# A change to a kernel

A Trainium2 kernel in raw Bass. Each change is traced through the code before it is run; then its result is given, and at the end why.

## The inputs

From the reference program:

~~~python
kernel_name = 'mk_lm_tower_d1_tok_ids256_r4_76e77f'
~~~

The reference program's inputs, by name, type and shape:

~~~text
x: int32 [32, 256]
L0_tok_emb: float32 [64, 128]
L0_tok_pos: float32 [8, 128]
L0_tok_lw1: float32 [128, 256]
L0_tok_lb1: float32 [256]
L0_tok_lw2: float32 [256, 128]
L0_tok_lb2: float32 [128]
L0_tok_lln_g: float32 [128]
L0_tok_lln_b: float32 [128]
L0_tok_pool_w: float32 [128, 128]
L0_tok_pool_b: float32 [128]
L0_tok_msg_w1: float32 [256, 128]
L0_tok_msg_b1: float32 [128]
L0_tok_msg_w2: float32 [128, 128]
L0_tok_msg_b2: float32 [128]
L0_tok_upd_w1: float32 [256, 128]
L0_tok_upd_b1: float32 [128]
L0_tok_upd_w2: float32 [128, 128]
L0_tok_upd_b2: float32 [128]
L0_tok_mln_g: float32 [128]
L0_tok_mln_b: float32 [128]
L0_tok_bc_w: float32 [128, 128]
L0_tok_bc_b: float32 [128]
L0_tok_fln_g: float32 [128]
L0_tok_fln_b: float32 [128]
L0_tok_head_w: float32 [128, 64]
L0_attn_w_qkv: float32 [64, 192]
L0_attn_w_proj: float32 [64, 64]
L0_attn_b_proj: float32 [64]
L0_attn_slopes: float32 [8]
L0_ffn_Wr: float32 [64, 8]
L0_ffn_W1s: float32 [64, 256]
L0_ffn_b1s: float32 [256]
L0_ffn_W2s: float32 [256, 64]
L0_ffn_b2s: float32 [64]
L0_ffn_W1p: float32 [8, 64, 256]
L0_ffn_b1p: float32 [8, 256]
L0_ffn_W2p: float32 [8, 256, 64]
L0_ffn_b2p: float32 [8, 64]
~~~

## The kernel

This version passes the check below. Parts that the changes do not touch are left out, as marked.

~~~python
from contextlib import ExitStack
import concourse.bass as bass
from concourse import mybir
from concourse.alu_op_type import AluOpType as ALU
ACT = mybir.ActivationFunctionType
F32 = mybir.dt.float32
F16 = mybir.dt.float16
BF16 = mybir.dt.bfloat16
I32 = mybir.dt.int32
AX_X = mybir.AxisListType.X
P = 128
VOCAB, POS, DT, ROUNDS, WIN = 64, 8, 128, 3, 4
NB, SEQ = 32, 256
CPB = SEQ // POS
NCHUNK = NB * CPB
HALF = NCHUNK // 2
HB = HALF // CPB
D, H, DH = 64, 8, 8
CH = 128
# ... lines 20 to 25 stand in the diff
NQ = NCHUNK // P
QT = P * POS
TAB = DT + D
TABP = TAB + DT
C_ID, C_CEN, C_DIFF, C_CAUS, C_II, C_BLK = 0, 128, 256, 384, 512, 576
C_THR, C_LOW, C_COL, C_INV, C_NEGC, C_END = 640, 648, 712, 720, 752, 880
W_Q, W_K, W_V, W_KC, W_QC, W_P, W_R, W_END = 0, 256, 512, 576, 640, 704, 768, 776
T_L1, T_L2, T_MA, T_MB, T_M2, T_UA, T_UB, T_U2 = 0, 256, 512, 640, 768, 896, 1024, 1152
T_PW, T_BC, T_BCT, T_HW, T_END = 1280, 1408, 1536, 1664, 1728
(B_L1, B_L2, B_LG, B_LB, B_PB, B_M1, B_M2, B_U1, B_MG, B_MB, B_BC, B_FG, B_FB, B_END) = (
    0, 2, 3, 4, 5, 6, 7, 8, 9, 10, 11, 12, 13, 14)
class Steps:
    def __init__(self, eng, sem):
        self.eng, self.sem, self.origin, self.k = eng, sem, 0, 0
    def step(self, ins):
        ins.then_inc(self.sem, 1)
        self.k += 1
    def settle(self):
        self.eng.wait_ge(self.sem, self.origin + self.k)
# ... lines 45 to 51 left out
def build(nc, ids, emb, pos, consts, towerw, towerb, updb2, attnw, bproj, slopes, w1, b1, w2, b2, out):
    mask_rows = nc.dram_tensor("mask_rows", [NQ, E * POS, P], F32).ap()
    out_v = out.rearrange("b (j c) d -> (b j) (c d)", c=POS)
    with ExitStack() as ctx:
        def sb(name, shape, dt=F32):
            return ctx.enter_context(nc.sbuf_tensor(name, shape, dt))
        PS = ctx.enter_context(nc.psum_tensor("PS", [P, 8, 512], F32))
        BANK_A, BANK_T, BANK_Q, BANK_O = 4, 5, 6, 7
        cst = sb("cst", [P, C_END])
        ident = cst[:, C_ID:C_ID + P]
        identb = sb("identb", [P, P], BF16)
        identh = sb("identh", [P, P], F16)
        pair_sum = sb("pair_sum", [P, D], F16)
        tw = sb("tw", [P, T_END])
        tb = sb("tb", [P, B_END])
        updb2_bc = sb("updb2_bc", [P, DT])
# ... lines 68 to 82 left out
        onehot = slab2[:, :].bitcast(BF16).rearrange("p (c n) -> p c n", c=POS)
        embt = sb("embt", [P, DT])
        postab = sb("postab", [P, 4, DT])
        htab = sb("htab", [P, 4, DT])
        table = sb("table", [P, POS, TABP], BF16)
        table3 = sb("table3", [P, POS, TABP], BF16)
        bcparts = sb("bcparts", [P, 3, NQ, TAB], BF16)
        rt = sb("rt", [P, TAB])
        bx = sb("bx", [P, TAB])
# ... lines 92 to 94 left out
        hT = sb("hT", [P, 2, HALF])
        slab = sb("slab", [P, 10240])
        w1_raw = slab[:, 10240 - NT1 * P:10240]
        pre = slab[:, 0:2 * (WIN + 1) * HALF].rearrange("p (f d n) -> p f d n", f=2, d=WIN + 1)
        slab3 = sb("slab3", [P, 12 * HALF])
        def part3(k, n, dt=F32):
            x = slab3[:, k * HALF:(k + n) * HALF]
            return x if dt is F32 else x.bitcast(dt)
        lnT, g1 = part3(0, 1), part3(1, 2).rearrange("p (f n) -> p f n", f=2)
        xt = part3(3, 1).rearrange("p (t n) -> p t n", t=4)
# ... lines 105 to 117 stand in the diff
        gring = slab[:, 0:GR * QT].rearrange("p (s n) -> p s n", s=GR)
        mb = slab[:, GR * QT:GR * QT + 4 * QT].rearrange("p (s n) -> p s n", s=4)
        h_res = sb("h_res", [P, NQ * POS * D])
        xs1 = sb("xs1", [P, QT], F16)
# ... lines 122 to 127 left out
        q32 = slab[:, 4 * QT:5 * QT].bitcast(F16).rearrange("p (g n) -> p g n", g=2)
        k32 = slab[:, 5 * QT:6 * QT].bitcast(F16).rearrange("p (g n) -> p g n", g=2)
        qk_hi = sb("qk_hi", [P, 4, 512], F16)
        vx = sb("vx", [P, POS, 2, 160])
        vdec = sb("vdec", [P, 4, D])
        ktok = sb("ktok", [P, 4, D])
        sbd = sb("sbd", [P, 4, D])
        qdec = sb("qdec", [P, 4, CH])
        probs = slab[:, 0:4 * QT].rearrange("p (s j n) -> p s j n", s=2, j=4)
        decay = sb("decay", [P, 4, 2, CH])
# ... lines 138 to 146 stand in the diff
        rw = sb("rw", [P, POS, E])
        rge = part3(6, 1).rearrange("p (c e j) -> p c e j", c=POS, e=E)
# ... lines 149 to 154 stand in the diff
        y_hi = slab2[:, 2 * QT:5 * QT // 2].bitcast(F16)
        y_lo = slab2[:, 5 * QT // 2:3 * QT].bitcast(F16)
        obuf = sb("obuf", [P, POS * D])
        SEMS = {}
        def s(name):
            if name not in SEMS:
                SEMS[name] = ctx.enter_context(nc.semaphore(name))
            return SEMS[name]
        block = ctx.enter_context(nc.Block())
        @block.sync
# ... lines 165 to 173 stand in the diff
                if k >= 2:
                    sp.wait_ge(s("onehot_ready"), k - 1)
                sp.dma_start(ids_stage[:, k % 2, :],
                             ids[2 * k * NCHUNK:2 * (k + 1) * NCHUNK].partition_broadcast(P)
                             ).then_inc(s(f"ld_ids{k}"), 16)
            sp.dma_start(updb2_bc[:, :], updb2.partition_broadcast(P)).then_inc(s("ld_rows"), 16)
            sp.dma_start(bproj_bc[:, :], bproj.partition_broadcast(P)).then_inc(s("ld_rows"), 16)
            sp.dma_start(w2_sb[:, :, :], w2.rearrange("p (t n) -> p t n", t=NT1)).then_inc(s("ld_ffn"), 16)
            sp.dma_start(b1_sb[:, :], b1).then_inc(s("ld_ffn"), 16)
            sp.dma_start(b2_sb[:, :], b2).then_inc(s("ld_ffn"), 16)
            with sp.Fori(0, NQ) as q:
                sp.wait_ge(s("mT_ready"), q + 1)
                sp.dma_start(mask_rows[bass.ds(q, 1)].rearrange("q r p -> (q r) p"), mT[:, :]
                             ).then_inc(s("m_stored"), 16)
            def load_masks(q, free):
                sp.wait_ge(s("m_stored"), q * 16 + 16)
                for pr in range(E // 2):
                    if free is not None:
                        sp.wait_ge(s("m_used"), free + pr)
                    for k in range(2):
                        e = 2 * pr + k
                        sp.dma_start(
                            mb[64 * k:64 * k + 64, pr:pr + 1, :],
                            mask_rows[bass.ds(q, 1), e * POS:(e + 1) * POS, :].rearrange("q r p -> q (r p)")
                            .partition_broadcast(64)).then_inc(s(f"m_loaded{pr}"), 16)
            sp.wait_ge(s("w1_ready"), 1)
            load_masks(0, None)
            with sp.Fori(1, NQ) as q:
                load_masks(q, q * 4 - 3)
            sp.wait_ge(s("out_done"), 16 * NQ)
        @block.tensor
        def _(pe):
            def mm(o, lhsT, rhs, start=True, stop=True):
                return nc.tensor.matmul(o, lhsT, rhs, start=start, stop=stop, skip_group_check=True)
            pe.wait_ge(s("xt_ready"), 4)
            for k in range(4):
                i = nc.tensor.transpose(PS[:, 0, k * P:(k + 1) * P], xt[:, k, :], ident)
# ... lines 211 to 213 left out
            for f in range(2):
                mm(PS[:, 1 + f, :], tw[:, T_L1 + f * P:T_L1 + (f + 1) * P], lnT[:, :]).then_inc(s("mlp1"), 1)
            for f in range(2):
                pe.wait_ge(s("g1_ready"), f + 1)
                mm(PS[:, 3, :], tw[:, T_L2 + f * P:T_L2 + (f + 1) * P], g1[:, f, :], start=f == 0, stop=False)
            for k in range(4):
                i = mm(PS[:, 3, k * P:(k + 1) * P], htab[:, k, :], ident, start=False, stop=True)
            i.then_inc(s("mlp2"), 1)
# ... lines 222 to 277 stand in the diff
                    pe.wait_ge(s("a_ucopy"), q * 4 + pair - 1)
                elif free is not None:
                    pe.wait_ge(s(free[0]), free[1])
                for c in (2 * pair, 2 * pair + 1):
                    o = PS[:, bank, (c % 2) * TAB:(c % 2 + 1) * TAB]
                    oh = onehot[:, c:c + 1, bass.ds(q * P, P)]
                    for part in range(3):
                        mm(o, identb[:, :], bcparts[:, part:part + 1, bass.ds(q, 1), :], start=part == 0, stop=False)
                    mm(o, oh, table[:, c, 0:TAB], start=False, stop=False)
                    i = mm(o, oh, table3[:, c, 0:TAB], start=False, stop=True)
# ... lines 288 to 308 left out
            def c_mask_transpose(q):
                pe.wait_ge(s("m_ready"), q + 1)
                nc.tensor.transpose(PS[:, BANK_T, 0:P], mtok[:, :], ident).then_inc(s("m_T"), 1)
# ... lines 312 to 423 left out
            pe.wait_ge(s("bc_ready"), 1)
            for pair in range(4):
                a_rows(0, pair, None)
            for pair in range(4):
# ... lines 428 to 434 stand in the diff
            b_chunk_queries(0)
            quad(0, True, True, False)
            with pe.Fori(1, NQ - 2) as q:
                quad(q, True, True, True)
# ... lines 439 to 517 left out
        def _(act):
            def a(o, i, f=ACT.Identity, **kw):
                return nc.scalar.activation(o, i, f, **kw)
            act.dma_start(cst[:, :], consts).then_inc(s("ld_cst"), 16)
            act.dma_start(slope_bc[:, :], slopes.partition_broadcast(P)).then_inc(s("ld_slope"), 16)
# ... lines 523 to 527 left out
            for j in range(4):
                for g in range(2):
                    a(decay[:, j, g, :], cst[:, C_DIFF:C_DIFF + P], ACT.Exp,
                      scale=neg_slope[:, 4 * g + j:4 * g + j + 1]).then_inc(s("decay_raw"), 1)
            a(kdec[:, :], slope_row[:, :, :], ACT.Exp, scale=cst[:, C_COL + 4:C_COL + 5]).then_inc(s("kdec_ready"), 1)
            a(dec[:, :], cst[0:D, C_NEGC:C_NEGC + CH], ACT.Exp, scale=slope_col[:, :]).then_inc(s("dec_raw"), 1)
            act.wait_ge(s("ld_tow"), 32)
            act.wait_ge(s("xtT"), 1)
            a(lnT[:, :], PS[:, 0, :], bias=tb[:, B_LB:B_LB + 1], scale=tb[:, B_LG:B_LG + 1]).then_inc(s("lnT_ready"), 1)
            for f in range(2):
                act.wait_ge(s("mlp1"), f + 1)
                a(g1[:, f, :], PS[:, 1 + f, :], ACT.Gelu, bias=tb[:, B_L1 + f:B_L1 + f + 1]).then_inc(s("g1_ready"), 1)
            act.wait_ge(s("mlp2"), 1)
            a(locd[:, :, :, :], PS[:, 3, :].rearrange("p (c o v) -> p c o v", o=1, v=VOCAB)
              .broadcast_to([P, POS, 2, VOCAB]), bias=tb[:, B_L2:B_L2 + 1]).then_inc(s("loc_ready"), 1)
# ... lines 543 to 581 stand in the diff
                    if c2 == 0 and (not isinstance(q, int) or q > 0):
                        act.wait_ge(s("a_u_used"), q)
                    src = PS[:, BANK_A if c2 % 2 == 0 else BANK_Q, 0:2 * TAB].rearrange("p (c n) -> p c n", c=2)[:, :, DT:TAB]
                    a(u_sb[:, 2 * c2:2 * c2 + 2, :], src, ACT.Copy).then_inc(s("a_ucopy"), 1)
            def a_high(q):
# ... lines 587 to 589 left out
                a(xhl[:, :, 0:D], xn[:, :, :], ACT.Copy).then_inc(s("a_hi"), 1)
            def a_evacuate(q):
# ... lines 592 to 595 left out
                a(xs1[:, :].rearrange("p (n c) -> p c n", c=POS), psT16.rearrange("p (c n) -> p c n", c=POS),
                  ACT.Copy).then_inc(s("xs1_ready"), 1)
            def c_high(q):
# ... lines 599 to 601 left out
                a(xhl2[:, :, 0:D], xn2[:, :, :], ACT.Copy).then_inc(s("c_hi"), 1)
            def c_evacuate(q):
                act.wait_ge(s("c_T"), q + 1)
                a(xs2[:, bass.ds(q * QT, QT)], psT16, ACT.Copy).then_inc(s("xs2_ready"), 1)
            def c_exp(q):
                act.wait_ge(s("r_log"), q + 1)
                a(rexp[:, :, :], rlog[:, :, :], ACT.Exp, scale=1.0 / SW).then_inc(s("r_exp"), 1)
            def c_mask_copy(q):
# ... lines 610 to 612 left out
                a(mT[:, :], PS[0:D, BANK_T, 0:P], ACT.Copy).then_inc(s("mT_ready"), 1)
            def b_high(q, uses):
                for u in uses:
# ... lines 616 to 618 left out
                    a(qk_hi[:, u % 4, :], PS[:, u % 4, :], ACT.Copy).then_inc(s("qk_hi_ready"), 1)
            def b_value_copies(q):
# ... lines 621 to 624 left out
                for g in range(2):
                    a(vx[:, :, g, :].rearrange("p n (j w) -> p n j w", w=40)[:, :, :, 0:DH], pv[:, :, g, :, :],
                      ACT.Copy).then_inc(s("vx_ready"), 1)
                act.wait_ge(s("ktok_mm"), q + 1)
                a(ktok[:, :, :], PS[:, BANK_A, 0:4 * D].rearrange("p (b n) -> p b n", b=4), ACT.Copy
# ... lines 630 to 676 left out
            def y_high(q):
# ... lines 678 to 680 left out
                a(y_hi[:, :], yacc[:, :], ACT.Copy).then_inc(s("yhi_ready"), 1)
# ... lines 682 to 684 left out
            def gelu(q, t):
# ... lines 686 to 688 left out
                a(gring[:, t % GR, :], PS[:, 2 * (t % 2):2 * (t % 2) + 2, :], ACT.Gelu,
                  bias=b1_sb[:, t:t + 1], scale=1.0 / SW).then_inc(s("gelu_done"), 1)
# ... lines 691 to 714 left out
        def _(dve):
            v = nc.vector
            ch = Steps(dve, s("dve_step"))
            tt = v.tensor_tensor
            def stats_tail(n, key, width):
                e, x = st[key], stx[key]
                ch.step(tt(x[:, 0, 0:n], e[:, 0:n, 1], e[:, 0:n, 4], ALU.subtract))
                ch.step(tt(x[:, 1, 0:n], e[:, 0:n, 2], e[:, 0:n, 5], ALU.add))
                ch.step(tt(x[:, 2, 0:n], e[:, 0:n, 1], e[:, 0:n, 4], ALU.add))
                ch.settle()
                ch.step(tt(x[:, 3, 0:n], x[:, 0, 0:n], x[:, 0, 0:n], ALU.mult))
                ch.step(v.tensor_scalar(x[:, 5, 0:n], x[:, 2, 0:n], 0.5, None, ALU.mult))
                ch.settle()
                ch.step(v.scalar_tensor_tensor(x[:, 0, 0:n], x[:, 3, 0:n], width / 4.0, x[:, 1, 0:n],
                                               ALU.mult, ALU.add))
                ch.settle()
                v.tensor_scalar(x[:, 4, 0:n], x[:, 0, 0:n], 1.0 / width, EPS, ALU.mult, ALU.add
                                ).then_inc(s("stats_" + key), 1)
            dve.wait_ge(s("ld_cst"), 16)
            v.tensor_copy(identb[:, :], ident).then_inc(s("identb_ready"), 1)
            v.tensor_copy(identh[:, :], ident).then_inc(s("identb_ready"), 1)
            dve.wait_ge(s("ld_slope"), 32)
            v.tensor_copy(slope_row[:, :, :], slope_bc[:, :].rearrange("p (h o) -> p h o", o=1)
                          .broadcast_to([P, H, DH])).then_inc(s("slope_ready"), 1)
# ... lines 739 to 750 stand in the diff
            for k in range(4):
                ch.step(v.bn_stats(st["t"][:, k, :], htab[:, k, :]))
            ch.settle()
            stats_tail(4, "t", DT)
            dve.wait_ge(s("rstd_t"), 1)
            for k in range(4):
                v.tensor_scalar(xt[:, k, :], htab[:, k, :], stx["t"][:, 5, k:k + 1], rstd["t"][:, k:k + 1],
                                ALU.subtract, ALU.mult).then_inc(s("xt_ready"), 1)
            dve.wait_ge(s("ld_tow"), 32)
            ch.step(v.tensor_copy(fb_bc[:, :], tb[:, B_FB:B_FB + 1].broadcast_to([P, P])))
            ch.step(v.tensor_copy(bx[:, 0:DT], tw[:, T_BC:T_BC + DT]))
            ch.settle()
            v.tensor_scalar(gh[:, :], tw[:, T_HW:T_HW + D], tb[:, B_FG:B_FG + 1], None, ALU.mult
                            ).then_inc(s("gh_ready"), 1)
            for k in range(4):
                dve.wait_ge(s(f"ld_ids{k}"), 16)
                v.tensor_scalar(onehot[:, 2 * k:2 * k + 2, :], ids_stage[:, k % 2, :],
                                cst[:, C_COL:C_COL + 1], None, ALU.is_equal).then_inc(s("onehot_ready"), 1)
            dve.wait_ge(s("loc_ready"), 1)
            v.tensor_scalar(locdb[:, :, :, :], locd[:, :, :, :], tb[:, B_BC:B_BC + 1], None, ALU.add
                            ).then_inc(s("locb_ready"), 1)
            for c in range(POS):
                dve.wait_ge(s("tab_hi"), c + 1)
# ... lines 774 to 784 stand in the diff
               ).then_inc(s("decay_ready"), 1)
# ... lines 786 to 839 stand in the diff
            def a_stats(q, pairs):
                for c2 in pairs:
                    dve.wait_ge(s("a_mm"), q * 4 + c2 + 1)
                    for c in (2 * c2, 2 * c2 + 1):
                        bank = BANK_A if c2 % 2 == 0 else BANK_Q
                        i = v.bn_stats(st["f"][:, c, :], PS[:, bank, (c % 2) * TAB:(c % 2) * TAB + DT])
                        if c % 2 == 0:
                            ch.step(i)
                    i.then_inc(s("a_stat"), 1)
                if pairs[-1] == 3:
# ... lines 850 to 852 left out
                    stats_tail(8, "f", DT)
            def a_hidden_stats(q):
                dve.wait_ge(s("a_h"), q + 1)
                for c in (1, 2, 3, 4, 5, 6, 7, 0):
                    ch.step(v.bn_stats(st["a"][:, c, :], h_res[:, bass.ds(q * POS * D + c * D, D)]))
                ch.settle()
                stats_tail(8, "a", D)
            def c_stats(q):
                if not isinstance(q, int) or q >= 0:
                    dve.wait_ge(s("h2_done"), q + 1)
                for c in (1, 2, 3, 4, 5, 6, 7, 0):
                    ch.step(v.bn_stats(st["c"][:, c, :], h_res[:, bass.ds(q * POS * D + c * D, D)]))
                ch.settle()
                stats_tail(8, "c", D)
            def c_logits(q):
                dve.wait_ge(s("r_mm"), q + 1)
                ps = PS[:, BANK_T, 0:POS * E].rearrange("p (c e) -> p c e", c=POS)
                ch.step(v.tensor_reduce(rmax[:, 0, :], ps, op=ALU.max, axis=AX_X))
                ch.settle()
                tt(rlog[:, :, :], ps, bc_d(rmax[:, 0, :], E), ALU.subtract).then_inc(s("r_log"), 1)
            def c_top2(q):
                dve.wait_ge(s("r_exp"), q + 1)
                ch.step(v.tensor_reduce(rmax[:, 1, :], rexp[:, :, :], op=ALU.add, axis=AX_X))
                ch.settle()
                ch.step(v.reciprocal(rmax[:, 2, :], rmax[:, 1, :]))
                ch.settle()
                ch.step(tt(rw[:, :, :], rexp[:, :, :], bc_d(rmax[:, 2, :], E), ALU.mult))
                ch.settle()
                wj = rw[:, :, :].rearrange("p c (o j) -> p c o j", o=1).broadcast_to([P, POS, E, E])
                we = rw[:, :, :].rearrange("p c (e o) -> p c e o", o=1).broadcast_to([P, POS, E, E])
                tt(rge[:, :, :, :], wj, we, ALU.is_ge).then_inc(s("r_ge"), 1)
            def c_top2_rest(q):
                dve.wait_ge(s("r_df"), q + 1)
                ch.step(v.tensor_reduce(rank[:, :, :], rdf[:, :, :, :], op=ALU.add, axis=AX_X))
                ch.settle()
                thr = cst[:, C_THR:C_THR + E].rearrange("p (o n) -> p o n", o=1).broadcast_to([P, POS, E])
# ... lines 889 to 898 left out
                tt(mtok[:, 0:POS * E].rearrange("p (e c) -> p c e", e=E), rw[:, :, :], bc_d(rmax[:, 3, :], E),
                   ALU.mult).then_inc(s("m_ready"), 1)
# ... lines 901 to 910 left out
            def b_decayed_values(q):
# ... lines 912 to 915 left out
                tt(vdec[:, :, :], pv, kdec[:, :].rearrange("p (o n) -> p o n", o=1).broadcast_to([P, 4, D]),
                   ALU.mult).then_inc(s("vdec_ready"), 1)
# ... lines 918 to 924 left out
            def b_masked_state(q):
                dve.wait_ge(s("kv_mm"), q + 1)
                tt(sbd[0:D, :, :], PS[0:D, BANK_A, 256:512].rearrange("p (b n) -> p b n", b=4),
                   cst[0:D, C_BLK:C_BLK + D].rearrange("p (o n) -> p o n", o=1).broadcast_to([D, 4, D]), ALU.mult
                   ).then_inc(s("sbd_ready"), 1)
            def b_mask(q, n):
                b = n // 2
                for j in (2 * (n % 2), 2 * (n % 2) + 1):
# ... lines 933 to 935 left out
                    tt(probs[:, b % 2, j, :].rearrange("p (a n) -> p a n", a=2),
                       PS[:, j, :].rearrange("p (a n) -> p a n", a=2),
                       decay[:, j, :, :].rearrange("p (o g) c -> p o (g c)", o=1).broadcast_to([P, 2, 2 * CH]),
                       ALU.mult).then_inc(s("mask_done"), 1)
            def b_output_low(q):
                for k in range(2):
# ... lines 942 to 944 left out
                    tt(lo, PS[64 * k:64 * k + 64, BANK_O, :].rearrange("p (b n) -> p b n", b=4), hi, ALU.subtract
                       ).then_inc(s("olo_ready"), 1)
            def b_residual(q):
# ... lines 948 to 950 left out
                v.scalar_tensor_tensor(hq, PS[:, BANK_O, :], SW ** -2, hq, ALU.mult, ALU.add
                                       ).then_inc(s("h2_done"), 1)
            def quad(q, has_n, has_a, has_c):
# ... lines 954 to 965 left out
                if has_a:
                    a_hidden_stats(q + 2)
# ... lines 968 to 972 left out
                if has_n:
                    b_split(q + 1, (4, 5, 6, 7))
                    b_decayed_values(q + 1)
                b_residual(q)
# ... lines 977 to 984 stand in the diff
            b_decayed_queries(0)
            a_hidden_stats(1)
            quad(0, True, True, False)
            with dve.Fori(1, NQ - 2) as q:
# ... lines 989 to 997 left out
            def use_unit(q, unit):
                acc = PS[:, BANK_Q - 2 * (unit % 2):BANK_Q + 2 - 2 * (unit % 2), :]
                dve.wait_ge(s("l2_done"), q * 9 + 2 * unit + 1)
                y2 = yacc[:, :].rearrange("p (k n) -> p k n", k=2)
                if unit == 0:
                    if not isinstance(q, int) or q > 0:
                        dve.wait_ge(s("ylo_ready"), q)
                    v.tensor_scalar(y2, acc, b2_sb[:, 0:1], None, ALU.add).then_inc(s("y_used"), 1)
# ... lines 1006 to 1008 left out
                v.scalar_tensor_tensor(ytmp[:, :].rearrange("p (k n) -> p k n", k=2), acc, b2_sb[:, unit:unit + 1],
                                       mb[:, pr, :].rearrange("p (k n) -> p k n", k=2), ALU.add, ALU.mult
                                       ).then_inc(s("y_used"), 1)
                dve.wait_ge(s("y_used"), q * 5 + unit + 1)
                tt(yacc[:, :], yacc[:, :], ytmp[:, :], ALU.add).then_inc(s("m_used"), 1)
                dve.wait_ge(s("m_used"), q * 4 + unit)
            def y_low(q):
# ... lines 1016 to 1018 left out
                tt(y_lo[:, :], yacc[:, :], y_hi[:, :], ALU.subtract).then_inc(s("ylo_ready"), 1)
            def finish(q):
# ... lines 1021 to 1023 left out
                tt(obuf[:, :], PS[:, BANK_Q, :], h_res[:, bass.ds(q * POS * D, POS * D)], ALU.add).then_inc(s("f_used"), 1)
# ... lines 1025 to 1037 left out
            y_low(NQ - 1)
            finish(NQ - 1)
        @block.gpsimd
        def _(pool):
            g = nc.gpsimd
# ... lines 1043 to 1048 stand in the diff
                                ).then_inc(s("rstd_" + key), 1)
            power("t", 1, 4)
            def split(raw, hi, lo, ready):
                chp.step(g.tensor_scalar(raw, raw, SW, 0.0, ALU.mult, ALU.add))
                chp.settle()
                chp.step(g.tensor_copy(hi, raw))
                chp.settle()
# ... lines 1056 to 1065 stand in the diff
                return x.rearrange("p (o n) -> p o n", o=1).broadcast_to([P, POS, D])
            def h_rows(q):
                return h_res[:, bass.ds(q * POS * D, POS * D)].rearrange("p (c n) -> p c n", c=POS)
            def a_hidden(q):
                power("f", q + 1)
                pool.wait_ge(s("rstd_f"), q + 1)
                pool.wait_ge(s("a_ucopy"), q * 4 + 4)
                g.tensor_tensor(xn[:, :, :], u_sb[:, :, :], bc_d(rstd["f"][:, :], D), ALU.mult
                                ).then_inc(s("a_u_used"), 1)
                pool.wait_ge(s("a_u_used"), q + 1)
                g.tensor_tensor(h_rows(q), xn[:, :, :], bc_row(hb[:, :]), ALU.add).then_inc(s("a_h"), 1)
            def normalize(q, key, x, x_hl):
                power(key, q + 1)
                chp.step(g.tensor_tensor(x[:, :, :], h_rows(q), bc_d(stx[key][:, 5, :], D), ALU.subtract))
                chp.settle()
                pool.wait_ge(s("rstd_" + key), q + 1)
                g.tensor_tensor(x[:, :, :], x[:, :, :], bc_d(rstd[key][:, :], D), ALU.mult
                                ).then_inc(s(key + "_xn"), 1)
                if key == "a":
                    g.tensor_tensor(h_rows(q), h_rows(q), bc_row(bproj_bc[:, :]), ALU.add).then_inc(s("h_bias"), 1)
                pool.wait_ge(s(key + "_xn"), q + 1)
                pool.wait_ge(s(key + "_hi"), q + 1)
                g.tensor_tensor(x_hl[:, :, D:2 * D], x[:, :, :], x_hl[:, :, 0:D], ALU.subtract
                                ).then_inc(s(key + "_lo"), 1)
            def c_ranks(q):
                low = cst[:, C_LOW:C_LOW + E * E].rearrange("p (o n) -> p o n", o=1).broadcast_to([P, POS, E * E])
                flat = rge[:, :, :, :].rearrange("p c e j -> p c (e j)")
                pool.wait_ge(s("r_ge"), q + 1)
                chp.step(g.tensor_tensor(flat, flat, low, ALU.mult))
                chp.settle()
                g.tensor_tensor(rdf[:, :, :, :], rge[:, :, :, :], rge[:, :, :, :].rearrange("p c e j -> p c j e"),
                                ALU.subtract).then_inc(s("r_df"), 1)
# ... lines 1098 to 1107 left out
            pool.wait_ge(s("ld_rows"), 32)
# ... lines 1109 to 1112 left out
            with pool.Fori(1, NQ - 2) as q:
                chp.enter(q, 1, POOL_PER_QUAD)
# ... lines 1115 to 1198 left out
~~~

## The check

Each version is built for the chip and then run in the instruction-level simulator with its race detector on. The run must end, and the outputs must be finite and agree with the reference within bounds. A version can fail by a data race, a semaphore race, a deadlock, NaN or inf, wrong values, a read of memory that it has not written, or a refusal by the build. The simulator fills memory that was never written with NaN and refuses most reads of bytes that still belong to an earlier tile.

## Change 1, to the kernel above

~~~diff
--- before.py
+++ after.py
@@ -20,6 +20,7 @@
 F, E = 256, 8
 NT1 = 2 * (E + 1)
 EPS = 1e-5
+WARM = 12
 PER_QUAD = 47
 POOL_PER_QUAD = 3
 SW = 64.0
@@ -105,13 +106,13 @@
         locd = part3(4, 2).rearrange("p (c k v) -> p c k v", c=POS, k=2)
         locdb = part3(6, 2).rearrange("p (c k v) -> p c k v", c=POS, k=2)
         tab_top = sb("tab_top", [P, 2, TABP], BF16)
-        tab_rest = sb("tab_rest", [P, TABP])
+        tab_rest = slab[:, 2 * (WIN + 1) * HALF:2 * (WIN + 1) * HALF + 2 * TABP].rearrange("p (k n) -> p k n", k=2)
         a_sb = part3(8, 2).rearrange("p (f n) -> p f n", f=2)
         msum = part3(10, 2).rearrange("p (f n) -> p f n", f=2)
         agg_sb = a_sb
         gu_sb = msum
         rtok = lnT.rearrange("p (t n) -> p t n", t=4), g1[:, 0, :].rearrange("p (t n) -> p t n", t=4)
-        bc_rest = slab[:, 0:NQ * TAB]
+        bc_rest = slab[:, 0:NQ * TAB // 2]
         ids_stage = slab[:, 0:4 * NCHUNK].bitcast(I32).rearrange("p (k n) -> p k n", k=2)
         psT16 = PS[:, BANK_T, :].bitcast(F16)
         GR = 6
@@ -138,9 +139,9 @@
         kdec = sb("kdec", [P, D])
         dec = sb("dec", [D, CH])
         ostk = part3(8, 1, F16)
-        st = {n: sb(f"st_{n}", [P, POS, 6]) for n in ("t", "f", "a", "c")}
-        stx = {n: sb(f"stx_{n}", [P, 6, POS]) for n in ("t", "f", "a", "c")}
-        rstd = {n: sb(f"rstd_{n}", [P, POS]) for n in ("t", "f", "a", "c")}
+        st = {n: sb(f"st_{n}", [P, POS, 6]) for n in ("t", "u", "f", "a", "c")}
+        stx = {n: sb(f"stx_{n}", [P, 6, POS]) for n in ("t", "u", "f", "a", "c")}
+        rstd = {n: sb(f"rstd_{n}", [P, POS]) for n in ("t", "u", "f", "a", "c")}
         rmax = sb("rmax", [P, 4, POS])
         rlog = sb("rlog", [P, POS, E])
         rexp = sb("rexp", [P, POS, E])
@@ -149,6 +150,8 @@
         rdf = part3(7, 1).rearrange("p (c e j) -> p c e j", c=POS, e=E)
         rank = sb("rank", [P, POS, E])
         mtok = sb("mtok", [P, P])
+        top_row = sb("top_row", [P, P])
+        updb1_all = sb("updb1_all", [P, 1])
         mT = sb("mT", [D, P])
         yacc = slab2[:, 0:QT]
         ytmp = slab2[:, QT:2 * QT]
@@ -165,9 +168,10 @@
         def _(sp):
             for k in range(2):
                 sp.dma_start(embt[64 * k:64 * k + 64, :], emb).then_inc(s("ld_emb"), 16)
-            for c in range(POS):
-                sp.dma_start(postab[64 * (c % 2):64 * (c % 2) + 64, c // 2, :],
-                             pos[c, :].partition_broadcast(64)).then_inc(s("ld_emb"), 16)
+            for k in range(2):
+                sp.dma_start(postab[64 * k:64 * k + 64, :, :],
+                             pos.rearrange("(c k) d -> k c d", k=2)[k].partition_broadcast(64)
+                             ).then_inc(s("ld_emb"), 16)
             sp.dma_start(tb[:, :], towerb).then_inc(s("ld_tow"), 16)
             sp.dma_start(tw[:, :], towerw).then_inc(s("ld_tow"), 16)
             for k in range(4):
@@ -222,56 +226,75 @@
             pe.wait_ge(s("gh_ready"), 1)
             mm(PS[:, 4, 0:D], cst[:, C_CEN:C_CEN + P], gh[:, :]).then_inc(s("ghc"), 1)
             pe.wait_ge(s("rt_ready"), 1)
+            mm(PS[:, 4, 192:193], tw[:, T_UB:T_UB + P], tb[:, B_M2:B_M2 + 1])
             mm(PS[:, 4, 64:64 + D], fb_bc[:, :], tw[:, T_HW:T_HW + D]).then_inc(s("hb_mm"), 1)
             pe.wait_ge(s("hb_ready"), 1)
             mm(PS[:, 4, 128:128 + D], tw[:, T_BCT:T_BCT + P], rt[:, DT:TAB]).then_inc(s("bx_mm"), 1)
             pe.wait_ge(s("locb_ready"), 1)
-            for c in range(POS):
+            pe.wait_ge(s("onehot_ready"), 4)
+            pe.wait_ge(s("bx_ready"), 1)
+            for c in range(POS + 2):
                 if c >= 2:
                     pe.wait_ge(s("tab_ready"), c - 1)
-                mm(PS[:, 5 + c % 2, 0:TAB], locdb[:, c, :, :], rt[:, :])
-                mm(PS[:, 5 + c % 2, TAB:TABP], locd[:, c, :, :], tw[:, T_PW:T_PW + P]).then_inc(s("tab_mm"), 1)
-            pe.wait_ge(s("tab_ready"), POS)
-            pe.wait_ge(s("onehot_ready"), 4)
+                    pe.wait_ge(s("tab_mid"), c - 1)
+                if c < POS:
+                    mm(PS[:, 5 + c % 2, 0:TAB], locdb[:, c, :, :], rt[:, :])
+                    mm(PS[:, 5 + c % 2, TAB:TABP], locd[:, c, :, :], tw[:, T_PW:T_PW + P]).then_inc(s("tab_mm"), 1)
+                if c >= 2:
+                    b = c - 2
+                    for f in range(2):
+                        oh = onehot[:, b, f * HALF:(f + 1) * HALF]
+                        mm(PS[:, 4 * f, :], table[:, b, TAB:TABP], oh, start=b == 0, stop=False)
+                        i = mm(PS[:, 4 * f, :], table3[:, b, TAB:TABP], oh, start=False, stop=b == POS - 1)
+                        if b == POS - 1:
+                            i.then_inc(s("summ"), 1)
+            def t_first(f, k):
+                pe.wait_ge(s(f"h_ready{f}"), k)
+                mm(PS[:, 4 * f + 1, :], tw[:, T_MB:T_MB + P], hT[:, f, :])
+                mm(PS[:, 4 * f, :], tw[:, T_MA:T_MA + P], hT[:, f, :]).then_inc(s(f"t_ab{f}"), 1)
+            def keep_warm(bank, n):
+                for _ in range(n):
+                    mm(PS[:, bank, :], identb[:, :], onehot[:, 0, 0:HALF])
+            t_first(0, 1)
+            pe.wait_ge(s("top_ready"), 1)
+            pe.wait_ge(s("ld_rows"), 32)
+            for w in range(2 * ROUNDS + 1):
+                x, y, rx, ry = w % 2, (w + 1) % 2, w // 2, (w - 1) // 2
+                if w >= 1:
+                    pe.wait_ge(s(f"t_gu{y}"), ry + 1)
+                    for t in range(4):
+                        i = mm(PS[:, 4 * y, t * P:(t + 1) * P], gu_sb[:, y, t * P:(t + 1) * P],
+                               tw[:, T_U2:T_U2 + P], start=False, stop=True)
+                    i.then_inc(s(f"t_r{y}"), 1)
+                if w < 2 * ROUNDS:
+                    if w == 1:
+                        pe.wait_ge(s("h_ready1"), 1)
+                    mm(PS[:, 4 * x + 3, :], tw[:, T_UA:T_UA + P], hT[:, x, :], start=True, stop=False)
+                if w >= 1:
+                    keep_warm(4 * y + 3, WARM)
+                    pe.wait_ge(s(f"t_xc{y}"), 4 * ry + 4)
+                    for t in range(4):
+                        i = nc.tensor.transpose(PS[:, 4 * y + 1, t * P:(t + 1) * P], rtok[y][:, t, :], ident)
+                    i.then_inc(s(f"t_T{y}"), 1)
+                if w + 1 < 2 * ROUNDS:
+                    t_first(y, (w + 1) // 2 + 1)
+                if w < 2 * ROUNDS:
+                    pe.wait_ge(s(f"t_sum{x}"), rx + 1)
+                    mm(PS[:, 4 * x + 2, :], tw[:, T_M2:T_M2 + P], msum[:, x, :]).then_inc(s(f"t_agg{x}"), 1)
+                    pe.wait_ge(s(f"t_a{x}"), rx + 1)
+                    mm(PS[:, 4 * x, :], top_row[:, :],
+                       updb2_bc[:, :].rearrange("p (o n) -> p o n", o=1).broadcast_to([P, 4, DT]), start=True, stop=False)
+                    for t in range(4):
+                        mm(PS[:, 4 * x, t * P:(t + 1) * P], hT[:, x, t * P:(t + 1) * P], ident, start=False, stop=False)
+                    pe.wait_ge(s(f"t_aggs{x}"), rx + 1)
+                    mm(PS[:, 4 * x + 3, :], tw[:, T_UB:T_UB + P], agg_sb[:, x, :], start=False, stop=True
+                       ).then_inc(s(f"t_u{x}"), 1)
             for f in range(2):
-                for c in range(POS):
-                    oh = onehot[:, c, f * HALF:(f + 1) * HALF]
-                    mm(PS[:, 4 * f, :], table[:, c, TAB:TABP], oh, start=c == 0, stop=False)
-                    i = mm(PS[:, 4 * f, :], table3[:, c, TAB:TABP], oh, start=False, stop=c == POS - 1)
-                i.then_inc(s("summ"), 1)
-            for r in range(ROUNDS):
-                for f in range(2):
-                    k = 2 * r + f + 1
-                    pe.wait_ge(s("h_ready"), k)
-                    mm(PS[:, 4 * f, :], tw[:, T_MA:T_MA + P], hT[:, f, :])
-                    mm(PS[:, 4 * f + 1, :], tw[:, T_MB:T_MB + P], hT[:, f, :]).then_inc(s("t_ab"), 1)
-                for f in range(2):
-                    k = 2 * r + f + 1
-                    pe.wait_ge(s("t_sum"), k)
-                    mm(PS[:, 4 * f + 2, :], tw[:, T_M2:T_M2 + P], msum[:, f, :]).then_inc(s("t_agg"), 1)
-                    mm(PS[:, 4 * f + 3, :], tw[:, T_UA:T_UA + P], hT[:, f, :], start=True, stop=False)
-                for f in range(2):
-                    pe.wait_ge(s("t_aggs"), 2 * r + f + 1)
-                    mm(PS[:, 4 * f + 3, :], tw[:, T_UB:T_UB + P], agg_sb[:, f, :], start=False, stop=True
-                       ).then_inc(s("t_u"), 1)
-                for f in range(2):
-                    pe.wait_ge(s("t_gu"), 2 * r + f + 1)
-                    for t in range(4):
-                        o = PS[:, 4 * f, t * P:(t + 1) * P]
-                        mm(o, gu_sb[:, f, t * P:(t + 1) * P], tw[:, T_U2:T_U2 + P], start=True, stop=False)
-                        i = mm(o, hT[:, f, t * P:(t + 1) * P], ident, start=False, stop=True)
-                    i.then_inc(s("t_r"), 1)
-                for f in range(2):
-                    pe.wait_ge(s("t_xc"), 4 * (2 * r + f + 1))
-                    for t in range(4):
-                        i = nc.tensor.transpose(PS[:, 4 * f + 1, t * P:(t + 1) * P], rtok[f][:, t, :], ident)
-                    i.then_inc(s("t_T"), 1)
-            pe.wait_ge(s("h_ready"), 2 * ROUNDS + 2)
-            pe.wait_ge(s("bx_ready"), 1)
-            for q in range(NQ):
-                o = PS[:, q // 2, (q % 2) * TAB:(q % 2 + 1) * TAB]
-                i = mm(o, hT[:, q // 4, (q % 4) * P:(q % 4 + 1) * P], bx[:, :])
-            i.then_inc(s("bc_mm"), 1)
+                pe.wait_ge(s(f"h_ready{f}"), ROUNDS + 1)
+                for q in range(4 * f, 4 * f + 4):
+                    o = PS[:, q // 2, (q % 2) * TAB:(q % 2 + 1) * TAB]
+                    i = mm(o, hT[:, q // 4, (q % 4) * P:(q % 4 + 1) * P], bx[:, :])
+                i.then_inc(s("bc_mm"), 1)
             def a_rows(q, pair, free):
                 bank = BANK_A if pair % 2 == 0 else BANK_Q
                 if pair >= 2:
@@ -428,7 +451,7 @@
                 a_rows(1, pair, ("a_ucopy", 3 + pair))
             a_transposes(0)
             pe.wait_ge(s("wa_ready"), 1)
-            pe.wait_ge(s("zero_ready"), 4)
+            pe.wait_ge(s("zero_ready"), 5)
             pe.wait_ge(s("xs1_ready"), 1)
             b_queries_keys(0, range(8))
             b_values(0)
@@ -543,39 +566,41 @@
             act.wait_ge(s("ghc"), 1)
             a(rt[:, DT:TAB], PS[:, 4, 0:D]).then_inc(s("rt_ready"), 1)
             act.wait_ge(s("hb_mm"), 1)
+            a(updb1_all[:, :], PS[:, 4, 192:193], bias=tb[:, B_U1:B_U1 + 1]).then_inc(s("updb1_ready"), 1)
             a(hb[:, :], PS[:, 4, 64:64 + D]).then_inc(s("hb_ready"), 1)
             act.wait_ge(s("bx_mm"), 1)
             a(bx[:, DT:TAB], PS[:, 4, 128:128 + D]).then_inc(s("bx_ready"), 1)
             for c in range(POS):
                 act.wait_ge(s("tab_mm"), c + 1)
                 if c >= 2:
-                    act.wait_ge(s("tab_ready"), c - 1)
+                    act.wait_ge(s("tab_mid"), c - 1)
                 a(tab_top[:, c % 2, :], PS[:, 5 + c % 2, 0:TABP], ACT.Copy).then_inc(s("tab_hi"), 1)
             for f in range(2):
                 act.wait_ge(s("summ"), f + 1)
-                a(hT[:, f, :], PS[:, 4 * f, :], bias=tb[:, B_PB:B_PB + 1], scale=1.0 / POS).then_inc(s("h_ready"), 1)
-            for r in range(ROUNDS):
-                for f in range(2):
-                    act.wait_ge(s("t_ab"), 2 * r + f + 1)
-                    a(a_sb[:, f, :], PS[:, 4 * f, :], bias=tb[:, B_M1:B_M1 + 1]).then_inc(s("t_a"), 1)
-                for f in range(2):
+                a(hT[:, f, :], PS[:, 4 * f, :], bias=tb[:, B_PB:B_PB + 1], scale=1.0 / POS
+                  ).then_inc(s(f"h_ready{f}"), 1)
+            act.wait_ge(s("updb1_ready"), 1)
+            for w in range(2 * ROUNDS + 1):
+                x, y, rx, ry = w % 2, (w + 1) % 2, w // 2, (w - 1) // 2
+                if w < 2 * ROUNDS:
+                    act.wait_ge(s(f"t_ab{x}"), rx + 1)
+                    a(a_sb[:, x, :], PS[:, 4 * x, :], bias=tb[:, B_M1:B_M1 + 1]).then_inc(s(f"t_a{x}"), 1)
+                if w >= 1:
+                    act.wait_ge(s(f"t_u{y}"), ry + 1)
+                    a(gu_sb[:, y, :], PS[:, 4 * y + 3, :], ACT.Gelu, bias=updb1_all[:, :]).then_inc(s(f"t_gu{y}"), 1)
+                if w < 2 * ROUNDS:
                     for d in range(WIN + 1):
-                        act.wait_ge(s("t_pre"), 5 * (2 * r + f) + d + 1)
-                        v = pre[:, f, d, :].rearrange("p (b n) -> p b n", b=HB)[:, :, d:CPB]
-                        a(v, v, ACT.Gelu).then_inc(s("t_g"), 1)
-                for f in range(2):
-                    act.wait_ge(s("t_agg"), 2 * r + f + 1)
-                    a(agg_sb[:, f, :], PS[:, 4 * f + 2, :], bias=tb[:, B_M2:B_M2 + 1]).then_inc(s("t_aggs"), 1)
-                for f in range(2):
-                    act.wait_ge(s("t_u"), 2 * r + f + 1)
-                    a(gu_sb[:, f, :], PS[:, 4 * f + 3, :], ACT.Gelu, bias=tb[:, B_U1:B_U1 + 1]).then_inc(s("t_gu"), 1)
-                for f in range(2):
-                    act.wait_ge(s("t_T"), 2 * r + f + 1)
-                    a(hT[:, f, :], PS[:, 4 * f + 1, :], bias=tb[:, B_MB:B_MB + 1], scale=tb[:, B_MG:B_MG + 1]
-                      ).then_inc(s("h_ready"), 1)
-            act.wait_ge(s("bc_mm"), 1)
-            a(bcparts[:, 0, :, :].rearrange("p (k a) n -> p k (a n)", k=4), PS[:, 0:4, 0:2 * TAB], ACT.Copy
-              ).then_inc(s("bc_hi"), 1)
+                        act.wait_ge(s(f"t_pre{x}"), 5 * rx + d + 1)
+                        v = pre[:, x, d, :].rearrange("p (b n) -> p b n", b=HB)[:, :, d:CPB]
+                        a(v, v, ACT.Gelu).then_inc(s(f"t_g{x}"), 1)
+                if w >= 1:
+                    act.wait_ge(s(f"t_T{y}"), ry + 1)
+                    a(hT[:, y, :], PS[:, 4 * y + 1, :], bias=tb[:, B_MB:B_MB + 1], scale=tb[:, B_MG:B_MG + 1]
+                      ).then_inc(s(f"h_ready{y}"), 1)
+            for f in range(2):
+                act.wait_ge(s("bc_mm"), f + 1)
+                a(bcparts[:, 0, 4 * f:4 * f + 4, :].rearrange("p (k a) n -> p k (a n)", k=2),
+                  PS[:, 2 * f:2 * f + 2, 0:2 * TAB], ACT.Copy).then_inc(s("bc_hi"), 1)
             def a_copies(q, pairs):
                 for c2 in pairs:
                     act.wait_ge(s("a_stat"), q * 4 + c2 + 1)
@@ -739,12 +764,7 @@
             v.tensor_scalar(neg_slope[:, :], slope_bc[:, :], -1.0, None, ALU.mult).then_inc(s("slope_ready"), 1)
             v.tensor_copy(rt[:, 0:DT], ident).then_inc(s("rt_id"), 1)
             v.tensor_copy(pair_sum[:, :], cst[:, C_II:C_II + D]).then_inc(s("zero_ready"), 1)
-            v.memset(vx[:, :, :, :], 0.0).then_inc(s("zero_ready"), 1)
-            v.memset(mtok[:, :], 0.0).then_inc(s("zero_ready"), 1)
-            v.memset(sbd[:, :, :], 0.0).then_inc(s("zero_ready"), 1)
-            ch.step(v.memset(qdec[64:128, :, :], 0.0))
-            ch.step(v.memset(table3[:, :, :], 0.0))
-            dve.wait_ge(s("ld_emb"), 160)
+            dve.wait_ge(s("ld_emb"), 64)
             for k in range(4):
                 tt(htab[:, k, :], embt[:, :], postab[:, k, :], ALU.add).then_inc(s("htab_ready"), 1)
             dve.wait_ge(s("htab_ready"), 4)
@@ -774,11 +794,9 @@
                 top, acc = tab_top[:, c % 2, :], PS[:, 5 + c % 2, 0:TABP]
                 ch.step(v.scalar_tensor_tensor(table[:, c, :], top, cst[:, C_COL + 3:C_COL + 4], acc,
                                                ALU.mult, ALU.add))
-                ch.step(tt(tab_rest[:, :], acc, top, ALU.subtract))
-                ch.settle()
-                v.scalar_tensor_tensor(table3[64:128, c, :], table[64:128, c, :], -1.0, tab_rest[64:128, :],
-                                       ALU.mult, ALU.add).then_inc(s("tab_ready"), 1)
-                dve.wait_ge(s("tab_ready"), c + 1)
+                if c >= 2:
+                    dve.wait_ge(s("tab_ready"), c - 1)
+                tt(tab_rest[:, c % 2, :], acc, top, ALU.subtract).then_inc(s("tab_mid"), 1)
             dve.wait_ge(s("decay_raw"), 8)
             tt(decay[:, :, :, :].rearrange("p j g c -> p (j g) c"), decay[:, :, :, :].rearrange("p j g c -> p (j g) c"),
                cst[:, C_CAUS:C_CAUS + CH].rearrange("p (o c) -> p o c", o=1).broadcast_to([P, H, CH]), ALU.mult
@@ -786,54 +804,61 @@
             dve.wait_ge(s("dec_raw"), 1)
             v.tensor_scalar(dec[:, :], dec[:, :], DH ** -0.5 / SW ** 2, None, ALU.mult).then_inc(s("decay_ready"), 1)
             inv = cst[:, C_INV:C_INV + CPB].rearrange("p (o n) -> p o n", o=1).broadcast_to([P, HB, CPB])
-            dve.wait_ge(s("ld_rows"), 32)
             def seqs(x):
                 return x.rearrange("p (b n) -> p b n", b=HB)
             for f in range(2):
                 for d in range(1, WIN + 1):
                     ch.step(v.memset(seqs(pre[:, f, d, :])[:, :, 0:d], 0.0))
-            for r in range(ROUNDS):
-                for f in range(2):
-                    dve.wait_ge(s("t_a"), 2 * r + f + 1)
-                    for d in range(WIN + 1):
-                        tt(seqs(pre[:, f, d, :])[:, :, d:CPB], seqs(PS[:, 4 * f + 1, :])[:, :, 0:CPB - d],
-                           seqs(a_sb[:, f, :])[:, :, d:CPB], ALU.add).then_inc(s("t_pre"), 1)
-                for f in range(2):
-                    base = 5 * (2 * r + f)
-                    dve.wait_ge(s("t_g"), base + 2)
-                    ch.step(tt(msum[:, f, :], pre[:, f, 0, :], pre[:, f, 1, :], ALU.add))
-                    for d in range(2, WIN + 1):
-                        dve.wait_ge(s("t_g"), base + d + 1)
-                        ch.settle()
-                        ch.step(tt(msum[:, f, :], msum[:, f, :], pre[:, f, d, :], ALU.add))
+            def messages(f, r, lags):
+                for d in lags:
+                    if d == 0:
+                        dve.wait_ge(s(f"t_a{f}"), r + 1)
+                    tt(seqs(pre[:, f, d, :])[:, :, d:CPB], seqs(PS[:, 4 * f + 1, :])[:, :, 0:CPB - d],
+                       seqs(a_sb[:, f, :])[:, :, d:CPB], ALU.add).then_inc(s(f"t_pre{f}"), 1)
+            def message_sum(f, r):
+                dve.wait_ge(s(f"t_g{f}"), 5 * r + 2)
+                ch.step(tt(msum[:, f, :], pre[:, f, 0, :], pre[:, f, 1, :], ALU.add))
+                for d in range(2, WIN + 1):
+                    dve.wait_ge(s(f"t_g{f}"), 5 * r + d + 1)
                     ch.settle()
-                    tt(seqs(msum[:, f, :]), seqs(msum[:, f, :]), inv, ALU.mult).then_inc(s("t_sum"), 1)
-                for f in range(2):
-                    dve.wait_ge(s("t_r"), 2 * r + f + 1)
-                    x = rtok[f]
-                    ch.step(tt(x, PS[:, 4 * f, :].rearrange("p (t n) -> p t n", t=4),
-                               updb2_bc[:, :].rearrange("p (o n) -> p o n", o=1).broadcast_to([P, 4, DT]), ALU.add))
+                    i = tt(msum[:, f, :], msum[:, f, :], pre[:, f, d, :], ALU.add)
+                    if d < WIN:
+                        ch.step(i)
+                i.then_inc(s(f"t_sum{f}"), 1)
+            for w in range(2 * ROUNDS + 1):
+                x, y, rx, ry = w % 2, (w + 1) % 2, w // 2, (w - 1) // 2
+                key = "tu"[y]
+                if w >= 1:
+                    dve.wait_ge(s(f"t_agg{y}"), ry + 1)
+                    tt(seqs(agg_sb[:, y, :]), seqs(PS[:, 4 * y + 2, :]), inv, ALU.mult).then_inc(s(f"t_aggs{y}"), 1)
+                if w < 2 * ROUNDS:
+                    messages(x, rx, (0, 1))
+                if w >= 1:
+                    dve.wait_ge(s(f"t_r{y}"), ry + 1)
+                    for t in range(4):
+                        ch.step(v.bn_stats(st[key][:, t, :], PS[:, 4 * y, t * P:(t + 1) * P]))
                     ch.settle()
+                    stats_tail(4, key, DT)
+                if w < 2 * ROUNDS:
+                    messages(x, rx, (2, 3, 4))
+                if w >= 1:
+                    dve.wait_ge(s("rstd_" + key), ry + 1 + (y == 0))
                     for t in range(4):
-                        ch.step(v.bn_stats(st["t"][:, 4 * f + t, :], x[:, t, :]))
-                ch.settle()
-                stats_tail(8, "t", DT)
-                dve.wait_ge(s("rstd_t"), r + 2)
-                for f in range(2):
-                    for t in range(4):
-                        k = 4 * f + t
-                        v.tensor_scalar(rtok[f][:, t, :], rtok[f][:, t, :], stx["t"][:, 5, k:k + 1],
-                                        rstd["t"][:, k:k + 1], ALU.subtract, ALU.mult).then_inc(s("t_xc"), 1)
-            dve.wait_ge(s("bc_hi"), 1)
-            acc = PS[:, 0:4, 0:2 * TAB]
-            def parts(k):
-                return bcparts[:, k, :, :].rearrange("p (k a) n -> p k (a n)", k=4)
-            rest = bc_rest.rearrange("p (k n) -> p k n", k=4)
-            ch.step(tt(rest, acc, parts(0), ALU.subtract))
-            ch.settle()
-            ch.step(v.tensor_copy(parts(1), rest))
-            ch.settle()
-            tt(parts(2), rest, parts(1), ALU.subtract).then_inc(s("bc_ready"), 1)
+                        v.tensor_scalar(rtok[y][:, t, :], PS[:, 4 * y, t * P:(t + 1) * P], stx[key][:, 5, t:t + 1],
+                                        rstd[key][:, t:t + 1], ALU.subtract, ALU.mult).then_inc(s(f"t_xc{y}"), 1)
+                if w < 2 * ROUNDS:
+                    message_sum(x, rx)
+            rest = bc_rest.rearrange("p (k n) -> p k n", k=2)
+            def bc_split(f):
+                dve.wait_ge(s("bc_hi"), f + 1)
+                parts = [bcparts[:, k, 4 * f:4 * f + 4, :].rearrange("p (k a) n -> p k (a n)", k=2) for k in range(3)]
+                ch.step(tt(rest, PS[:, 2 * f:2 * f + 2, 0:2 * TAB], parts[0], ALU.subtract))
+                ch.settle()
+                ch.step(v.tensor_copy(parts[1], rest))
+                ch.settle()
+                tt(parts[2], rest, parts[1], ALU.subtract).then_inc(s("bc_ready"), 1)
+                dve.wait_ge(s("bc_ready"), f + 1)
+            bc_split(0)
             dve.wait_ge(s("kdec_ready"), 1)
             def bc_d(x, width):
                 return x.rearrange("p (c o) -> p c o", o=1).broadcast_to([P, POS, width])
@@ -977,8 +1002,9 @@
                 if has_n:
                     b_decayed_queries(q + 1)
             a_stats(0, (0, 1, 2, 3))
+            bc_split(1)
+            a_hidden_stats(0)
             a_stats(1, (0, 1, 2, 3))
-            a_hidden_stats(0)
             dve.wait_ge(s("decay_ready"), 2)
             b_split(0, range(8))
             b_decayed_values(0)
@@ -1043,6 +1069,8 @@
             chp = Steps(pool, s("pool_step"))
             g.memset(minus_half[:, :], -0.5).then_inc(s("half_ready"), 1)
             pool.wait_ge(s("half_ready"), 1)
+            g.memset(table3[:, :, :], 0.0).then_inc(s("table3_zero"), 1)
+            pool.wait_ge(s("table3_zero"), 1)
             def power(key, count, n=POS):
                 pool.wait_ge(s("stats_" + key), count)
                 g.tensor_tensor(rstd[key][:, 0:n], stx[key][:, 4, 0:n], minus_half[:, 0:n], ALU.pow
@@ -1056,10 +1084,25 @@
                 g.tensor_tensor(lo, raw, hi, ALU.subtract).then_inc(s(ready), 1)
             pool.wait_ge(s("ld_attn"), 16)
             split(wa[:, :], wa_hi[:, :], wa_lo[:, :], "wa_ready")
+            g.memset(vx[:, :, :, :], 0.0).then_inc(s("zero_ready"), 1)
+            g.memset(mtok[:, :], 0.0).then_inc(s("zero_ready"), 1)
+            g.memset(sbd[:, :, :], 0.0).then_inc(s("zero_ready"), 1)
+            chp.step(g.memset(top_row[:, :], 0.0))
+            chp.settle()
+            g.memset(top_row[0:1, :], 1.0).then_inc(s("top_ready"), 1)
+            pool.wait_ge(s("top_ready"), 1)
+            g.memset(qdec[64:128, :, :], 0.0).then_inc(s("zero_ready"), 1)
+            pool.wait_ge(s("zero_ready"), 5)
+            for c in range(POS):
+                pool.wait_ge(s("tab_mid"), c + 1)
+                g.tensor_tensor(table3[64:128, c, :], tab_rest[64:128, c % 2, :], table[64:128, c, :], ALU.subtract
+                                ).then_inc(s("tab_ready"), 1)
+            pool.wait_ge(s("tab_ready"), POS)
             pool.wait_ge(s("ld_w1"), 16)
             split(w1_raw.rearrange("p (t n) -> p t n", t=NT1), w1_hi[:, :, :], w1_lo[:, :, :], "w1_ready")
             for r in range(ROUNDS):
-                power("t", r + 2)
+                power("t", r + 2, 4)
+                power("u", r + 1, 4)
             def bc_d(x, width):
                 return x.rearrange("p (c o) -> p c o", o=1).broadcast_to([P, POS, width])
             def bc_row(x):
~~~

### Trace

1. Diff in order.
 - Constants: WARM=12.
 - Buffers: `tab_rest` moves to slab with two slots; `bc_rest` is halved; "u" statistics, `top_row` and `updb1_all` are new.
 - SP: `postab` loads go from 8 to 2 DMAs.
 - PE: a matmul into bank 4 column 192; table and summary loops are merged; the tower is software-pipelined over w=0..6 with per-half semaphores; `bc_mm` is raised twice; `zero_ready` wait becomes 5.
 - ACT: `updb1_all`, per-half order, no agg copy, two `bc_hi` copies.
 - DVE: memsets removed, `ld_emb` 64, `tab_mid`, new tower, `bc_split`, `a_hidden_stats(0)` moved earlier.
 - Pool: table3 memset, moved memsets, `top_row`, table3 subtraction, alternating "t"/"u" powers.

2. Slab columns. `pre` is 0..5120, TABP=320, so `tab_rest` is 5120..5760. `w1_raw` starts at 10240-2304=7936 and `ids_stage` ends at 4096. No live overlap. `k32` (5120..6144) is written only in the attention phase, after PE has passed the `tab_ready` waits. `bc_rest` needs 4*192=768 columns and has 8*192/2=768. SBUF shrinks: 1280 bytes go, about 932 come.

3. postab. `pos.rearrange("(c k) d -> k c d", k=2)[k]` gives rows 2c+k as [4,128], broadcast to 64 partitions. The old code put row c at half c%2, slot c//2, which is the same. Increments to `ld_emb`: 2+2 DMAs, 64. It matches the wait.

4. Moved zeroing. `zero_ready` gets pair_sum from DVE and vx, mtok, sbd, qdec from Pool: 5 in all, so a wait for 5 is met by no subset. Could a later writer overtake a Pool memset? ACT's vx copies and DVE's sbd write (`kv_mm`) follow PE work issued after `zero_ready` 5; mtok follows through the router chain. That closes through PE.

5. Table loop. DVE writes `table[c]` with a dve_step increment, then `tab_rest[c%2]` with `tab_mid`, with no settle between. The second op does not read `table`. Does `tab_mid` cover the table write for Pool and PE? The Trainium skill's PSUM page says the VectorE queue is strict FIFO; its VectorE page's stale-read warning is for a following op on the same engine without a semaphore. Here the consumers wait on the later op's completion, so the write is covered.
 Slots: DVE at c=2 waits `tab_ready` 1, so Pool has read slot 0; at c=7 it waits 6. ACT at c=2 waits `tab_mid` 1, meaning both reads of tab_top[0] are finished. PE at c=2 waits both at 1 before rewriting bank 5 and reading table[0]; at c=9 it waits 8 and reads b=7. There is no cycle: DVE c=0 and c=1 need nothing from Pool.
 table3 is zeroed by Pool with `table3_zero` waited, then partitions 64..127 get rest-table, the old value.

6. Bank 4. The column 192 matmul and the hb matmul both use start=True and neither is accumulated later. ACT reads both after `hb_mm`, and PE waits `hb_ready` then `bx_ready` before the summary sum opens bank 4. First-flags in banks 0, 4, 5 and 6 do not clear one another.

7. Arithmetic of the tower. The old agg was M2·(msum·inv)+bM2, then UB. Now (M2·msum)·inv goes through UB, and the bias is UB·bM2+bU1: `mm(..., tw[:, T_UB...], tb[:, B_M2...])` plus bias B_U1. inv varies by column, so it commutes. `top_row` has row 0 ones, so its product is updb2 in every row, across 4×128=512 columns. Pool writes it with a settle, and PE waits `top_ready` and `ld_rows` 32.

8. w=0 (x=0). PE t_first(0,1) writes banks 1 and 0 after `h_ready0`; UA goes to bank 3; t_first(1,1) writes banks 5 and 4. ACT writes a_sb0; DVE emits five t_pre0; ACT applies five gelus; DVE raises t_sum0. PE writes bank 2, then waits t_a0 before rewriting bank 0, then t_aggs0, which DVE supplies at the top of its w=1. Nothing before that point in DVE needs PE's w=1.

9. w=1 (x=1,y=0). ACT: a_sb1, then t_u0=1, then gelu into gu_sb0, which aliases msum0. PE read msum0 before t_u0. PE adds U2 to bank 0 with start=False, whose bits were set by the group in w=0. DVE reads bank 0 for bn_stats and t_xc0 while PE writes banks 7 and 3: `keep_warm(3,12)` follows t_gu0, so ACT has left bank 3. PE waits t_xc0=4, transposes into bank 1 (DVE's message reads came earlier), and t_first(0,2) waits h_ready0=2 before rewriting 1 and 0. DVE's rewrite of msum0 at w=2 follows its t_r0 wait. agg_sb0 aliases a_sb0: DVE writes it after its own message reads, and ACT rewrites it at w=2 after having waited t_u0.

10. Middle w=3 (x=1,y=0,rx=ry=1): t_gu0 2, t_xc0 8, h_ready0 3, t_sum1 2, t_aggs1 2. Last w=6 (y=1,ry=2): t_gu1 3, t_xc1 12, t_T1 3. DVE's w=6 supplies t_aggs1=3, which PE waits for at the end of w=5. Powers: t at 2,3,4 and u at 1,2,3 alternate as DVE produces them; DVE waits rstd_t ry+2 and rstd_u ry+1. h_ready ends at 4 for each half, which is ROUNDS+1.

11. Same-engine reads. `updb1_all` is read by ACT after waiting `updb1_ready`. stx[...,5,...] is settled inside stats_tail. message_sum settles before each read of msum. The initial memsets of `pre` precede t_pre increments, which ACT and t_g pass back.

12. bc parts. f=0 uses banks 0,1 and q 0..3; f=1 uses banks 2,3. PE starts a_rows(0) on bc_ready 1, which needs only parts 0..3. Could b_queries_keys(0) overwrite banks 2,3 while bc_split(1) reads them? PE waits xs1_ready 1, which follows the transposes of normalized rows, hence stats_a, hence a_hidden_stats(0), placed after bc_split(1) and its own `bc_ready` wait. It closes. Later q≥4 rows follow the same chain. The overlay of u_sb is left out, so a clash with bc_rest cannot be judged.

13. Reordering. DVE now needs a_h 1 before a_stats(1). Pool's a_hidden(0) needs stats_f 1 and a_ucopy 4, both from row 0. PE's a_rows(1, pair 2) then waits a_ucopy 5, after DVE resumes. The printed waits form no cycle; the Pool prologue itself is left out. Semaphores grow by about 19, far from doubling.

14. The printed lines show no fault. The riskiest access is bc_split(1) reading banks 2,3 after PE has been released, closed by `a_hidden_stats(0)` following it and `pe.wait_ge(s("xs1_ready"), 1)`. Next is `table` signalled through `tab_mid`, closed by VectorE's FIFO completion. The forecast is a pass, with some doubt for overlays in omitted lines.

Verdict before the run: it passes the check (chance of passing: 82 in 100).

### Result

The version passed the check.

## Why change 1 passed

A near version failed with a data race:

~~~text
RaceCondition: Serialization hazard (Pool instruction with Q7 core 0 reading SBUF partitions 64-79 then Pool instruction with Q7 core 4 reading SBUF partitions 64-79): the earlier instruction is Pool instruction #25 and engine Pool is only synchronized with Pool instructions through #23 when the current instruction issues; two Q7 cores both reading, or both writing, the same 16 SBUF partitions at the same time can corrupt data and hang the Pool engine (seen on trn2 hardware). Make the Pool engine wait for the earlier instruction's completion before it issues the current one.
Earlier instruction:
[cut]
~~~

From that version to this one:

~~~diff
--- before.py
+++ after.py
@@ -21,4 +21,5 @@
 NT1 = 2 * (E + 1)
 EPS = 1e-5
+WARM = 12
 PER_QUAD = 47
 POOL_PER_QUAD = 3
@@ -252,4 +253,7 @@
                 mm(PS[:, 4 * f + 1, :], tw[:, T_MB:T_MB + P], hT[:, f, :])
                 mm(PS[:, 4 * f, :], tw[:, T_MA:T_MA + P], hT[:, f, :]).then_inc(s(f"t_ab{f}"), 1)
+            def keep_warm(bank, n):
+                for _ in range(n):
+                    mm(PS[:, bank, :], identb[:, :], onehot[:, 0, 0:HALF])
             t_first(0, 1)
             pe.wait_ge(s("top_ready"), 1)
@@ -268,4 +272,5 @@
                     mm(PS[:, 4 * x + 3, :], tw[:, T_UA:T_UA + P], hT[:, x, :], start=True, stop=False)
                 if w >= 1:
+                    keep_warm(4 * y + 3, WARM)
                     pe.wait_ge(s(f"t_xc{y}"), 4 * ry + 4)
                     for t in range(4):
@@ -1093,4 +1098,5 @@
                 g.tensor_tensor(table3[64:128, c, :], tab_rest[64:128, c % 2, :], table[64:128, c, :], ALU.subtract
                                 ).then_inc(s("tab_ready"), 1)
+            pool.wait_ge(s("tab_ready"), POS)
             pool.wait_ge(s("ld_w1"), 16)
             split(w1_raw.rearrange("p (t n) -> p t n", t=NT1), w1_hi[:, :, :], w1_lo[:, :, :], "w1_ready")
~~~

The place that could most easily have broken is the Pool queue after the table loop. The subtraction works on `table3[64:128, c, :]` and `tab_rest[64:128, c % 2, :]`, an operand starting at partition 64, so Q7 core 0 serves partitions 64-79. The next compute is `split(w1_raw...)`, whose operands start at partition 0, so core 4 serves 64-79. Nothing between them ordered the cores: `pool.wait_ge(s("ld_w1"), 16)` waits on a DMA.

The message says exactly this: core 0 reading 64-79, then core 4 reading 64-79, with Pool "only synchronized" through #23 while the earlier is #25. The instructions are cut, so the pair is likely the last subtraction and split's first `tensor_scalar`. Of the differing lines, only `pool.wait_ge(s("tab_ready"), POS)` touches Pool; WARM and `keep_warm` are PE work. It waits for all eight subtractions to complete.

The rule comes from the message; the GPSIMD page adds only that consecutive Pool instructions are no barrier between cores. The same shift occurs elsewhere and is closed: `top_ready` is waited before the `qdec[64:128]` memset, `zero_ready` 5 after it. The PE overlays hold through `t_xc`, `h_ready` and `xs1_ready`.

On a chip. No chip run of this version is shown, and a pass in the simulator leaves that open.

The trace in hindsight. The forecast was right, but no step tests the risk the near version shows. Step 5 treats the subtraction only as data flow and never asks which Q7 cores serve partitions 64..127 or what Pool issues next; `pool.wait_ge(s("tab_ready"), POS)` goes unmentioned, and step 14 ranks other accesses as riskiest.

The numbers of step 2 hold. With QT=1024, `k32` is `slab[:, 5 * QT:6 * QT]`, which is 5120..6144, so that range stands. So does "about 932 come": the new u statistics are 192+192+32 bytes, `top_row` 512, `updb1_all` 4, together 932. 

Step 12 rests partly on left-out lines (the xs1 chain); the pass settles it in the simulator.

To carry over. When a change puts a Pool compute instruction on operands starting at partition 64 beside one starting at 0, check that Pool waits for the earlier one's completion, since the Q7 cores are counted from the operand's start partition.
